# A change to a kernel

A Trainium2 kernel in Tile for eight cores. Each change is traced through the code before it is run; then its result is given, and at the end why.

## The inputs

From the reference program:

~~~python
kernel_name = 'mk_vit_tower_postln_d1_tok_img256_r4_0890c2'
~~~

The reference program's inputs, by name, type and shape, before any split over the cores:

~~~text
x: bfloat16 [128, 64, 64, 64]
L0_tok_ln_q_w: bfloat16 [64]
L0_tok_ln_q_b: bfloat16 [64]
L0_tok_Wq: bfloat16 [64, 64]
L0_tok_ln_kv_w: bfloat16 [64]
L0_tok_ln_kv_b: bfloat16 [64]
L0_tok_Wkv: bfloat16 [128, 64]
L0_tok_proj_w: bfloat16 [64, 64]
L0_tok_proj_b: bfloat16 [64]
L0_attn_w_qkv: bfloat16 [64, 192]
L0_attn_w_proj: bfloat16 [64, 64]
L0_attn_b_proj: bfloat16 [64]
L0_attn_slopes: bfloat16 [8]
L0_ffn_router_w: bfloat16 [8, 64]
L0_ffn_w1: bfloat16 [8, 64, 64]
L0_ffn_b1: bfloat16 [8, 64]
L0_ffn_w2: bfloat16 [8, 64, 64]
L0_ffn_b2: bfloat16 [8, 64]
~~~

## The kernel

This version passes the check below. Lines that stand in the diff are not repeated here, as marked.

~~~python
import concourse.bass as bass
import concourse.tile as tile
from concourse import mybir
F32 = mybir.dt.float32
BF = mybir.dt.bfloat16
AF = mybir.ActivationFunctionType
OP = mybir.AluOpType
AX = mybir.AxisListType
NPAIR = 8
EPS = 1e-5
def input_shard_spec():
    return {"x": (("core_a", "core_b", "hbm"), None, None, None)}
def kernel(tc, ins, outs):
    nc = tc.nc
    V, S, G, T, SY = nc.vector, nc.scalar, nc.gpsimd, nc.tensor, nc.sync
    x = ins["x"]
    out = outs[0]
# ... lines 18 to 35 stand in the diff
        G.memset(idf[:], 0.0)
        G.affine_select(out=idf[:], in_=idf[:], compare_op=OP.not_equal, fill=1.0, base=0,
                        pattern=[[-1, 128]], channel_multiplier=1)
        idb = C([128, 128], BF, "idb")
        V.tensor_copy(idb[:], idf[:])
        onesbd = C([128, 128], BF, "onesbd")
        G.memset(onesbd[:], 0.0)
        G.memset(onesbd[0:64, 0:64], 1.0 / 64)
        G.memset(onesbd[64:128, 64:128], 1.0 / 64)
        cbd = C([128, 128], F32, "cbd")
        V.tensor_sub(cbd[:], idf[:], onesbd[:])
        cbd_b = C([128, 128], BF, "cbd_b")
        V.tensor_copy(cbd_b[:], cbd[:])
        cbd2_b = C([128, 128], BF, "cbd2_b")
        V.tensor_scalar_mul(cbd2_b[:], cbd[:], 2.0)
        poolw = C([128, 128], BF, "poolw")
        V.tensor_scalar_mul(poolw[:], idf[:], 1.0 / 16)
        cdup = C([64, 128], F32, "cdup")
        V.tensor_copy(cdup[:, 0:64], cbd[0:64, 0:64])
        V.tensor_copy(cdup[:, 64:128], cbd[0:64, 0:64])
        hm16 = C([128, 16], F32, "hm16")
        G.memset(hm16[:], 1.0)
        G.affine_select(out=hm16[:], in_=hm16[:], compare_op=OP.is_ge, fill=0.0, base=0,
                        pattern=[[-8, 16]], channel_multiplier=1)
        G.affine_select(out=hm16[:], in_=hm16[:], compare_op=OP.is_ge, fill=0.0, base=7,
                        pattern=[[8, 16]], channel_multiplier=-1)
        hm8 = C([128, 8], F32, "hm8")
        V.tensor_add(hm8[:], hm16[:, 0:8], hm16[:, 8:16])
        hsw = C([128, 2, 32], BF, "hsw")
        G.memset(hsw[:], 0.0)
        stw = C([128, 2, 32], BF, "stw")
        G.memset(stw[:], 0.0)
        for hf in range(2):
# ... lines 69 to 84 stand in the diff
            t = C(shape, BF, name)
            (eng or S).dma_start(out=t[:], in_=ap)
            return t
        names = ["L0_tok_ln_q_w", "L0_tok_ln_q_b", "L0_tok_ln_kv_w", "L0_tok_ln_kv_b", "L0_tok_proj_b", "L0_attn_b_proj"]
        vecs = C([128, 6], BF, "vecs")
        b1raw = C([128, 4], BF, "b1raw")
        with nc.allow_non_contiguous_dma(reason="tiny vectors"):
            for i, nm in enumerate(names):
                for d in range(2):
                    S.dma_start(out=vecs[64 * d:64 * d + 64, i:i + 1], in_=ins[nm].rearrange("(p o) -> p o", o=1))
            S.dma_start(out=b1raw[:], in_=ins["L0_ffn_b1"].rearrange("(a b) f -> (b f) a", b=2))
        vf = C([128, 6], F32, "vf")
        V.tensor_copy(vf[:], vecs[:])
        b1 = C([128, 4], F32, "b1")
        V.tensor_copy(b1[:], b1raw[:])
        lnqw, lnqb, lnkw, lnkb, projb, bproj = [vf[:, i:i + 1] for i in range(6)]
        wkv = load(ins["L0_tok_Wkv"][:, :], [128, 64], "wkv")
        wq = load(ins["L0_tok_Wq"][:, :], [64, 64], "wq")
        prj = load(ins["L0_tok_proj_w"][:, :], [64, 64], "prj")
        wqkv = load(ins["L0_attn_w_qkv"][:, :], [64, 192], "wqkv")
        wpj = load(ins["L0_attn_w_proj"][:, :], [64, 64], "wpj")
        rw = load(ins["L0_ffn_router_w"][:, :], [8, 64], "rw")
        w1r = C([128, 8, 64], BF, "w1r")
        for d in range(2):
            S.dma_start(out=w1r[64 * d:64 * d + 64, :, :], in_=ins["L0_ffn_w1"].rearrange("e c f -> c e f"))
        w2r = C([128, 4, 64], BF, "w2r")
        S.dma_start(out=w2r[:], in_=ins["L0_ffn_w2"].rearrange("(a b) f c -> (b f) a c", b=2))
        b2r = load(ins["L0_ffn_b2"][:, :], [8, 64], "b2r")
        slop = C([128, 8], BF, "slop")
        S.dma_start(out=slop[:], in_=ins["L0_attn_slopes"].rearrange("(o h) -> o h", o=1).to_broadcast([128, 8]))
        nsl = C([128, 8], F32, "nsl")
        V.tensor_scalar_mul(nsl[:], slop[:], -1.0)
        def transpose_sb(src, rows, cols, name, dup=1):
            p = psA.tile([128, 128], BF, name="a", tag="a")
            T.transpose(p[0:cols, 0:rows], src, idb[0:rows, 0:rows])
            t = C([cols, dup * rows], F32, name)
            for d in range(dup):
                V.tensor_copy(t[:, d * rows:(d + 1) * rows], p[0:cols, 0:rows])
            return t
        def blockdiag(dst, ps, c0):
            G.memset(dst, 0.0)
            V.tensor_copy(dst[0:64, 0:64], ps[0:64, c0:c0 + 64])
            V.tensor_copy(dst[64:128, 64:128], ps[64:128, c0:c0 + 64])
        wkvT = transpose_sb(wkv[:], 128, 64, "wkvT")
        wkvTs = C([64, 128], F32, "wkvTs")
        V.tensor_scalar_mul(wkvTs[:], wkvT[:], lnkw[0:64])
        p = pa()
        T.matmul(p[:, 0:128], lhsT=cdup[:], rhs=wkvTs[:], start=True, stop=True)
# ... lines 133 to 139 stand in the diff
        p = pa()
        T.matmul(p[:, 0:64], lhsT=cdup[:], rhs=wqTs[:], start=True, stop=True)
        wq_bd = C([128, 128], BF, "wq_bd")
        blockdiag(wq_bd[:], p, 0)
        p = pa()
        T.matmul(p[:, 0:1], lhsT=wqT[:], rhs=lnqb[0:64], start=True, stop=True)
# ... lines 146 to 158 stand in the diff
        V.tensor_copy(wvTd[:, 64:128], wkvT[:, 64:128])
        T.matmul(p[:, 0:1], lhsT=wvTd[:], rhs=lnkb[0:64], start=True, stop=True)
        bv = C([128, 1], F32, "bv")
        V.tensor_copy(bv[:], p[:, 0:1])
        p = pa()
        T.matmul(p[:, 0:1], lhsT=prjT[:], rhs=bv[0:64], start=True, stop=True)
        cprj = C([128, 1], F32, "cprj")
        V.tensor_add(cprj[:], p[:, 0:1], projb)
        wf = C([64, 192], F32, "wf")
        V.tensor_copy(wf[:], wqkv[:])
        lq_bd = C([128, 128], BF, "lq_bd")
        lk_bd = C([128, 128], BF, "lk_bd")
        lkv_bd = C([128, 256], BF, "lkv_bd")
        p = pa()
        T.matmul(p[:, 0:192], lhsT=idup[:], rhs=wf[:], start=True, stop=True)
        blockdiag(lq_bd[:], p, 0)
# ... lines 175 to 188 stand in the diff
        p = pa()
# ... lines 190 to 223 stand in the diff
            V.tensor_copy(w1p[64 * d:64 * d + 64, d, :, :], w1r[64 * d:64 * d + 64].rearrange("p (a b) f -> p a (b f)", b=2))
        w2c = C([128, 4, 64], BF, "w2c")
        for a in range(4):
            p = psA.tile([128, 128], BF, name="a", tag="a")
            T.transpose(p[0:64, :], w2r[:, a, :], idb[:])
            w2T = C([64, 128], F32, "w2T%d" % a)
            V.tensor_copy(w2T[:], p[0:64, :])
            p2 = pa()
            T.matmul(p2[:, 0:64], lhsT=w2T[:], rhs=cdup[:, 0:64], start=True, stop=True)
            V.tensor_copy(w2c[:, a, :], p2[:, 0:64])
        rwT = transpose_sb(rw[:], 8, 64, "rwT")
        p = pa()
        T.matmul(p[:, 0:8], lhsT=idup[:], rhs=rwT[:], start=True, stop=True)
        rw_bd = C([128, 16], BF, "rw_bd")
        G.memset(rw_bd[:], 0.0)
        V.tensor_copy(rw_bd[0:64, 0:8], p[0:64, 0:8])
        V.tensor_copy(rw_bd[64:128, 8:16], p[64:128, 0:8])
        b2T = transpose_sb(b2r[:], 8, 64, "b2T")
        b2Td = C([64, 2, 16], F32, "b2Td")
        V.memset(b2Td[:], 0.0)
        V.tensor_copy(b2Td[:, 0, 0:8], b2T[:])
        V.tensor_copy(b2Td[:, 1, 8:16], b2T[:])
        b2c = C([16, 2, 64], BF, "b2c")
        for d in range(2):
# ... lines 248 to 483 stand in the diff
~~~

## The check

Each version is built for the chip and then run in the instruction-level simulator with its race detector on. The run must end, and the outputs must be finite and agree with the reference within bounds. A version can fail by a data race, a semaphore race, a deadlock, NaN or inf, wrong values, a read of memory that it has not written, or a refusal by the build. The simulator fills memory that was never written with NaN and refuses most reads of bytes that still belong to an earlier tile. Tile gives a tile its slot at its first write; tiles of one tag take their slots in the order in which the code first writes them, while other ready work may be reordered; a deadlock over slots is found when the kernel is built.

## Change 1, to the kernel above

~~~diff
--- before.py
+++ after.py
@@ -18,18 +18,18 @@
     from contextlib import ExitStack
     with ExitStack() as es:
         cst = es.enter_context(tc.tile_pool(name="cst", bufs=1))
-        xp = es.enter_context(tc.tile_pool(name="xp", bufs=3))
+        xp = es.enter_context(tc.tile_pool(name="xp", bufs=4))
         wk = es.enter_context(tc.tile_pool(name="wk", bufs=2))
         ch = es.enter_context(tc.tile_pool(name="ch", bufs=4))
-        psA = es.enter_context(tc.tile_pool(name="psA", bufs=4, space=bass.MemoryType.PSUM))
+        dr = es.enter_context(tc.tile_pool(name="dr", bufs=2, space=bass.MemoryType.DRAM))
+        psA = es.enter_context(tc.tile_pool(name="psA", bufs=3, space=bass.MemoryType.PSUM))
         psB = es.enter_context(tc.tile_pool(name="psB", bufs=2, space=bass.MemoryType.PSUM))
-        psC = es.enter_context(tc.tile_pool(name="psC", bufs=2, space=bass.MemoryType.PSUM))
+        psH = es.enter_context(tc.tile_pool(name="psH", bufs=1, space=bass.MemoryType.PSUM))
+        psY = es.enter_context(tc.tile_pool(name="psY", bufs=1, space=bass.MemoryType.PSUM))
         def pa(name="a", dt=F32, n=512):
             return psA.tile([128, n], dt, name=name, tag="a")
         def pb(name="b"):
             return psB.tile([128, 512], F32, name=name, tag="b")
-        def pc(name="c"):
-            return psC.tile([128, 512], F32, name=name, tag="c")
         def C(shape, dt, name):
             return cst.tile(shape, dt, name=name)
         idf = C([128, 128], F32, "idf")
@@ -69,16 +69,6 @@
             V.tensor_copy(hsw[:, hf, 16 * hf:16 * hf + 16], hm16[:])
             G.memset(stw[0:64, hf, 16 * hf:16 * hf + 8], 1.0 / 64)
             G.memset(stw[64:128, hf, 16 * hf + 8:16 * hf + 16], 1.0 / 64)
-        bcw = C([128, 2, 128], BF, "bcw")
-        for hf in range(2):
-            tmp = C([128, 4, 32], BF, "bct%d" % hf)
-            V.memset(tmp[:], 0.0)
-            V.tensor_copy(tmp[:, :, 16 * hf:16 * hf + 16], hm16[:].unsqueeze(1).to_broadcast([128, 4, 16]))
-            p = psA.tile([128, 128], BF, name="a", tag="a")
-            T.transpose(p[:], tmp[:].rearrange("p a b -> p (a b)"), idb[:])
-            V.tensor_copy(bcw[:, hf, :], p[:])
-        hmfull = C([128, 8, 256], BF, "hmfull")
-        V.tensor_copy(hmfull[:], hm8[:].unsqueeze(2).to_broadcast([128, 8, 256]))
         hbd = C([128, 128], F32, "hbd")
         V.tensor_copy(hbd[:].rearrange("p (a d) -> p a d", d=8), hm16[:].unsqueeze(2).to_broadcast([128, 16, 8]))
         def load(ap, shape, name, eng=None):
@@ -133,7 +123,10 @@
         wk_bd = C([128, 128], BF, "wk_bd")
         blockdiag(wk_bd[:], p, 0)
         wv_bd = C([128, 128], BF, "wv_bd")
-        blockdiag(wv_bd[:], p, 64)
+        G.memset(wv_bd[:], 0.0)
+        wvv = wv_bd[:].rearrange("p (d i h) -> p i h d", i=2, h=8)
+        for d in range(2):
+            V.tensor_copy(wvv[64 * d:64 * d + 64, d, :, :], p[64 * d:64 * d + 64, 64:128].rearrange("p (h d) -> p h d", d=8))
         wqT = transpose_sb(wq[:], 64, 64, "wqT", dup=2)
         wqTs = C([64, 64], F32, "wqTs")
         V.tensor_scalar(wqTs[:], wqT[:, 0:64], lnqw[0:64], 0.125, op0=OP.mult, op1=OP.mult)
@@ -146,13 +139,20 @@
         bq = C([128, 1], F32, "bq")
         V.tensor_scalar_mul(bq[:], p[:, 0:1], 0.125)
         prjT = transpose_sb(prj[:], 64, 64, "prjT", dup=2)
+        perm = C([64, 128], F32, "perm")
+        V.tensor_copy(perm[:].rearrange("p (d i h) -> p i h d", i=2, h=8),
+                      idf[0:64, 0:64].rearrange("p (h d) -> p h d", d=8).unsqueeze(1).to_broadcast([64, 2, 8, 8]))
+        imk = C([128, 2], F32, "imk")
+        for d in range(2):
+            V.tensor_reduce(out=imk[:, d:d + 1], in_=hm16[:].rearrange("p (a i) -> p i a", i=2)[:, d, :], axis=AX.X, op=OP.add)
         prj_bd = C([128, 128], BF, "prj_bd")
         p = pa()
         idup = C([64, 128], F32, "idup")
         V.tensor_copy(idup[:, 0:64], idf[0:64, 0:64])
         V.tensor_copy(idup[:, 64:128], idf[0:64, 0:64])
-        T.matmul(p[:, 0:64], lhsT=idup[:], rhs=prjT[:, 0:64], start=True, stop=True)
-        blockdiag(prj_bd[:], p, 0)
+        T.matmul(p[:, 0:64], lhsT=perm[:], rhs=prjT[:, 0:64], start=True, stop=True)
+        for d in range(2):
+            V.tensor_scalar_mul(prj_bd[:, 64 * d:64 * d + 64], p[:, 0:64], imk[:, d:d + 1])
         p = pa()
         wvTd = C([64, 128], F32, "wvTd")
         V.tensor_copy(wvTd[:, 0:64], wkvT[:, 64:128])
@@ -175,14 +175,22 @@
         blockdiag(lk_bd[:], p, 64)
         V.tensor_copy(lkv_bd[:, 0:128], lk_bd[:])
         blockdiag(lkv_bd[:, 128:256], p, 128)
+        lqh = C([128, 8, 128], BF, "lqh")
+        hcol = C([128, 8, 128], BF, "hcol")
+        G.memset(hcol[:], 1.0)
+        for pat, bs, in (([[-1, 8], [0, 2], [1, 8], [0, 8]], 0),):
+            G.affine_select(out=hcol[:], in_=hcol[:], compare_op=OP.is_equal, fill=0.0, base=bs, pattern=pat, channel_multiplier=0)
+        V.tensor_mul(lqh[:], lq_bd[:].unsqueeze(1).to_broadcast([128, 8, 128]), hcol[:])
         wvT = transpose_sb(wqkv[:, 128:192], 64, 64, "lwvT", dup=2)
         wpjT = transpose_sb(wpj[:], 64, 64, "wpjT", dup=2)
         p = pa()
         T.matmul(p[:, 0:64], lhsT=wpjT[:], rhs=cdup[:, 0:64], start=True, stop=True)
         wpc = C([128, 64], F32, "wpc")
         V.tensor_copy(wpc[:], p[:, 0:64])
-        wpc_b = C([128, 64], BF, "wpc_b")
-        V.tensor_copy(wpc_b[:], wpc[:])
+        wpc_bd = C([128, 128], BF, "wpc_bd")
+        G.memset(wpc_bd[:], 0.0)
+        for d in range(2):
+            V.tensor_copy(wpc_bd[64 * d:64 * d + 64, 64 * d:64 * d + 64], wpc[64 * d:64 * d + 64, :])
         wpm = C([64, 8, 64], F32, "wpm")
         for h in range(8):
             V.tensor_scalar_mul(wpm[:, h, :], wpc[0:64, :], hm8[0:64, h:h + 1])
@@ -190,34 +198,40 @@
         T.matmul(p[:], lhsT=wvT[:], rhs=wpm[:].rearrange("p a b -> p (a b)"), start=True, stop=True)
         mp = C([128, 512], BF, "mp")
         V.tensor_copy(mp[:], p[:])
-        p = pa()
-        T.matmul(p[:, 0:1], lhsT=cdup[:], rhs=bproj[0:64], start=True, stop=True)
         SC = 8.0 ** -0.5
-        dif = C([128, 128], F32, "dif")
-        G.iota(dif[:], pattern=[[1, 128]], base=0, channel_multiplier=-1, allow_small_or_imprecise_dtypes=True)
-        V.tensor_scalar_max(dif[:], dif[:], 0.0)
-        lm = C([128, 8, 128], F32, "lm")
+        jm = C([128, 1], F32, "jm")
+        G.iota(jm[0:64], pattern=[[0, 1]], base=0, channel_multiplier=1, allow_small_or_imprecise_dtypes=True)
+        G.iota(jm[64:128], pattern=[[0, 1]], base=0, channel_multiplier=1, allow_small_or_imprecise_dtypes=True)
+        irow = C([128, 64], F32, "irow")
+        G.iota(irow[:], pattern=[[1, 64]], base=0, channel_multiplier=0, allow_small_or_imprecise_dtypes=True)
+        dif = C([128, 64], F32, "dif")
+        V.tensor_scalar(dif[:], irow[:], jm[:], 0.0, op0=OP.subtract, op1=OP.max)
+        lm = C([128, 8, 64], F32, "lm")
         for h in range(8):
             S.activation(lm[:, h, :], dif[:], AF.Exp, scale=nsl[:, h:h + 1])
         V.tensor_scalar_mul(lm[:], lm[:], SC)
-        G.affine_select(out=lm[:], in_=lm[:], compare_op=OP.is_ge, fill=0.0, base=0,
-                        pattern=[[0, 8], [1, 128]], channel_multiplier=-1)
+        for d in range(2):
+            G.affine_select(out=lm[64 * d:64 * d + 64], in_=lm[64 * d:64 * d + 64], compare_op=OP.is_ge, fill=0.0, base=0,
+                            pattern=[[0, 8], [1, 64]], channel_multiplier=-1)
         nslp = C([128, 1], F32, "nslp")
         ntmp = C([128, 8], F32, "ntmp")
         V.tensor_mul(ntmp[:], nsl[:], hm8[:])
         V.tensor_reduce(out=nslp[:], in_=ntmp[:], axis=AX.X, op=OP.add)
-        irow = C([128, 128], F32, "irow")
-        G.iota(irow[:], pattern=[[1, 128]], base=0, channel_multiplier=0, allow_small_or_imprecise_dtypes=True)
-        qdt = C([128, 128], F32, "qdt")
+        qdt = C([128, 64], F32, "qdt")
         S.activation(qdt[:], irow[:], AF.Exp, scale=nslp[:])
         V.tensor_scalar_mul(qdt[:], qdt[:], SC)
-        icol = C([128, 1], F32, "icol")
-        G.iota(icol[:], pattern=[[0, 1]], base=128, channel_multiplier=-1, allow_small_or_imprecise_dtypes=True)
-        kdt = C([128, 8], F32, "kdt")
-        S.activation(kdt[:], nsl[:], AF.Exp, scale=icol[:])
-        kdf = C([128, 2, 8, 8], F32, "kdf")
-        for d in range(2):
-            V.tensor_copy(kdf[:, d, :, :], kdt[:].unsqueeze(2).to_broadcast([128, 8, 8]))
+        icol = C([128, 4], F32, "icol")
+        for k, b0 in enumerate((64, 128, 192, 64)):
+            G.iota(icol[:, k:k + 1], pattern=[[0, 1]], base=b0, channel_multiplier=-1, allow_small_or_imprecise_dtypes=True)
+        V.tensor_scalar_max(icol[:], icol[:], 0.0)
+        kdt = C([128, 4, 8], F32, "kdt")
+        for k in range(4):
+            S.activation(kdt[:, k, :], nsl[:], AF.Exp, scale=icol[:, k:k + 1])
+        G.memset(kdt[64:128, 0, :], 0.0)
+        G.memset(kdt[64:128, 3, :], 0.0)
+        kdf = C([128, 4, 16, 8], F32, "kdf")
+        for d in range(2):
+            V.tensor_copy(kdf[:, :, 8 * d:8 * d + 8, :], kdt[:].unsqueeze(3).to_broadcast([128, 4, 8, 8]))
         w1p = C([128, 2, 4, 128], BF, "w1p")
         G.memset(w1p[:], 0.0)
         for d in range(2):
@@ -248,236 +262,320 @@
             p = pa()
             T.matmul(p[0:16, 0:64], lhsT=b2Td[:, d, :], rhs=cdup[:, 0:64], start=True, stop=True)
             V.tensor_copy(b2c[:, d, :], p[0:16, 0:64])
-        ebw = C([16, 2, 4, 2, 64], BF, "ebw")
-        G.memset(ebw[:], 1.0)
-        G.affine_select(out=ebw[:], in_=ebw[:], compare_op=OP.is_equal, fill=0.0, base=0,
-                        pattern=[[-8, 2], [-2, 4], [-1, 2], [0, 64]], channel_multiplier=1)
-        mine = C([128, 16, 128], BF, "mine")
         epsc = C([128, 1], F32, "epsc")
         V.memset(epsc[:], EPS)
+        LNEXP = "natural_log_exp_and_others"
+        xts, sqs, abcs, hps, h2s, cbs = {}, {}, {}, {}, {}, {}
         def rsqrt(out_, in_, tmp, scale=1.0):
             S.activation(tmp, in_, AF.Ln, bias=epsc[:], scale=scale)
             S.activation(out_, tmp, AF.Exp, scale=-0.5)
-        for pr in range(NPAIR):
-            xt = xp.tile([128, 4096], BF, name="xt", tag="xt")
+        def XV(t):
+            return t[:].rearrange("p (ph i pw j) -> p i j ph pw", ph=16, i=4, pw=16, j=4)
+        def gL(pr):
+            xt = xp.tile([128, 4096], BF, name="xt", tag="xt", bufs=3)
             SY.dma_start(out=xt[:], in_=x[2 * pr:2 * pr + 2].rearrange("b c h w -> (b c) (h w)"))
-            xv = xt[:].rearrange("p (ph i pw j) -> p i j ph pw", ph=16, i=4, pw=16, j=4)
-            sq = wk.tile([128, 4096], BF, name="sq", tag="sq")
-            S.activation(sq[:], xt[:], AF.Square)
-            sv = sq[:].rearrange("p (ph i pw j) -> p i j ph pw", ph=16, i=4, pw=16, j=4)
-            pool_ps = pc("pool")
+            sq = xp.tile([128, 4096], BF, name="sq", tag="sq", bufs=2)
+            xts[pr], sqs[pr] = xt, sq
+            for k in range(4):
+                sl = slice(1024 * k, 1024 * k + 1024)
+                G.tensor_mul(sq[:, sl], xt[:, sl], xt[:, sl])
+                yield
+        def chunkmm(dst, lhsT, src, j, first=True, last=True):
+            for i in range(4):
+                T.matmul(dst[:, i * 128:(i + 1) * 128], lhsT=lhsT, rhs=src[:, i, :, 2 * j:2 * j + 2, :],
+                         start=(first and i == 0), stop=(last and i == 3), skip_group_check=True)
+        def gA(pr):
+            xv, sv = XV(xts[pr]), XV(sqs[pr])
+            h_ps = psH.tile([128, 512], F32, name="h", tag="h")
+            hps[pr] = h_ps
             for n in range(16):
-                T.matmul(pool_ps[:, 0:256], lhsT=poolw[:], rhs=xv[:, n // 4, n % 4, :, :], start=(n == 0), stop=(n == 15))
-            pool_f = wk.tile([128, 256], F32, name="pool_f")
-            V.tensor_scalar_add(pool_f[:], pool_ps[:, 0:256], cprj[:])
+                T.matmul(h_ps[:, 0:256], lhsT=poolw[:], rhs=xv[:, n // 4, n % 4, :, :], start=(n == 0), stop=False, skip_group_check=True)
             pool_b = wk.tile([128, 256], BF, name="pool_b")
-            S.copy(pool_b[:], pool_ps[:, 0:256])
-            qst = pc("qst")
+            S.copy(pool_b[:], h_ps[:, 0:256])
+            yield
+            qst = pa("qst")
             T.matmul(qst[:, 0:256], lhsT=cbd_b[:], rhs=pool_b[:], start=True, stop=True)
             qsq = wk.tile([128, 256], BF, name="qsq")
             S.activation(qsq[:], qst[:, 0:256], AF.Square)
-            qvp = pc("qvp")
+            qvp = pa("qvp")
             T.matmul(qvp[:, 0:256], lhsT=onesbd[:], rhs=qsq[:], start=True, stop=True)
             T.matmul(qvp[:, 256:512], lhsT=wq_bd[:], rhs=pool_b[:], start=True, stop=True)
-            qrs = wk.tile([128, 256], F32, name="qrs")
+            qrs = wk.tile([128, 256], F32, name="qrs", bufs=1)
             rsqrt(qrs[:], qvp[:, 0:256], qrs[:])
-            qn = wk.tile([128, 256], F32, name="qn")
+            qn = wk.tile([128, 256], F32, name="qn", bufs=1)
             V.tensor_mul(qn[:], qvp[:, 256:512], qrs[:])
             qb = wk.tile([128, 256], BF, name="qb")
             V.tensor_scalar_add(qb[:], qn[:], bq[:])
+            yield
             mean_ps = pb("mean")
             ex2_ps = pb("ex2")
-            for (dst, src) in ((mean_ps, xv), (ex2_ps, sv)):
-                for j in range(8):
+            for (dst, src, w) in ((mean_ps, xv, stw), (ex2_ps, sv, stw)):
+                for hf in range(2):
                     for i in range(4):
-                        T.matmul(dst[32 * (j % 4):32 * (j % 4) + 32, i * 128:(i + 1) * 128],
-                                 lhsT=stw[:, j // 4, :], rhs=src[:, i, :, 2 * j:2 * j + 2, :],
-                                 start=(j // 4 == 0 and i == 0), stop=(j // 4 == 1 and i == 3), skip_group_check=True)
-            msq = wk.tile([128, 512], F32, name="msq")
+                        for g in range(4):
+                            j = 4 * hf + g
+                            T.matmul(dst[32 * g:32 * g + 32, i * 128:(i + 1) * 128],
+                                     lhsT=w[:, hf, :], rhs=src[:, i, :, 2 * j:2 * j + 2, :],
+                                     start=(hf == 0 and i == 0), stop=(hf == 1 and i == 3), skip_group_check=True)
+                yield
+            msq = wk.tile([128, 512], F32, name="msq", bufs=1)
             S.activation(msq[:], mean_ps[:], AF.Square)
             var = wk.tile([128, 512], F32, name="var")
             V.tensor_sub(var[:], ex2_ps[:], msq[:])
             rst = wk.tile([128, 512], F32, name="rst")
             rsqrt(rst[:], var[:], var[:])
+            yield
             s_ps = pb("s")
-            vs = []
             for j in range(8):
                 kp = pa("kp")
-                for i in range(4):
-                    T.matmul(kp[:, i * 128:(i + 1) * 128], lhsT=wk_bd[:], rhs=xv[:, i, :, 2 * j:2 * j + 2, :],
-                             start=(i == 0), stop=(i == 3), skip_group_check=True)
+                chunkmm(kp, wk_bd[:], xv, j)
                 pkq = ch.tile([128, 16, 32], BF, name="pkq")
                 V.tensor_mul(pkq[:], kp[:].rearrange("p (n q) -> p n q", n=16),
                              qb[:, 32 * j:32 * j + 32].unsqueeze(1).to_broadcast([128, 16, 32]))
                 T.matmul(s_ps[32 * (j % 4):32 * (j % 4) + 32, :], lhsT=hsw[:, j // 4, :],
                          rhs=pkq[:].rearrange("p n q -> p (n q)"), start=(j // 4 == 0), stop=(j // 4 == 1), skip_group_check=True)
-                vp = pa("vp")
-                for i in range(4):
-                    T.matmul(vp[:, i * 128:(i + 1) * 128], lhsT=wv_bd[:], rhs=xv[:, i, :, 2 * j:2 * j + 2, :],
-                             start=(i == 0), stop=(i == 3), skip_group_check=True)
-                vb = ch.tile([128, 512], BF, name="vb", tag="vb", bufs=10)
-                S.copy(vb[:], vp[:])
-                vs.append(vb)
-            ss = wk.tile([128, 512], BF, name="ss")
-            V.tensor_mul(ss[:], s_ps[:], rst[:])
+                yield
+            ss = wk.tile([128, 16, 32], BF, name="ss")
+            V.tensor_mul(ss[:].rearrange("p n q -> p (n q)"), s_ps[:], rst[:])
             mx = wk.tile([128, 32], BF, name="mx")
-            V.tensor_reduce(out=mx[:], in_=ss[:].rearrange("p (n q) -> p q n", n=16), axis=AX.X, op=OP.max)
-            sd = wk.tile([128, 512], BF, name="sd")
-            V.tensor_sub(sd[:].rearrange("p (n q) -> p n q", n=16), ss[:].rearrange("p (n q) -> p n q", n=16),
-                         mx[:].unsqueeze(1).to_broadcast([128, 16, 32]))
-            ee = wk.tile([128, 512], BF, name="ee")
+            V.tensor_reduce(out=mx[:], in_=ss[:].rearrange("p n q -> p q n"), axis=AX.X, op=OP.max)
+            sd = wk.tile([128, 16, 32], BF, name="sd")
+            V.tensor_sub(sd[:], ss[:], mx[:].unsqueeze(1).to_broadcast([128, 16, 32]))
+            yield
+            ee = wk.tile([128, 16, 32], BF, name="ee")
             S.activation(ee[:], sd[:], AF.Exp)
             sm = wk.tile([128, 32], F32, name="sm")
-            V.tensor_reduce(out=sm[:], in_=ee[:].rearrange("p (n q) -> p q n", n=16), axis=AX.X, op=OP.add)
+            V.tensor_reduce(out=sm[:], in_=ee[:].rearrange("p n q -> p q n"), axis=AX.X, op=OP.add)
             rs = wk.tile([128, 32], F32, name="rs")
             V.reciprocal(rs[:], sm[:])
-            er = wk.tile([128, 512], F32, name="er")
-            G.tensor_mul(er[:], ee[:], rst[:])
-            aw = wk.tile([128, 512], BF, name="aw")
-            G.tensor_mul(aw[:].rearrange("p (n q) -> p n q", n=16), er[:].rearrange("p (n q) -> p n q", n=16),
-                         rs[:].unsqueeze(1).to_broadcast([128, 16, 32]))
-            h_ps = pc("h")
+            er = wk.tile([128, 16, 32], F32, name="er", bufs=1)
+            G.tensor_mul(er[:].rearrange("p n q -> p (n q)"), ee[:].rearrange("p n q -> p (n q)"), rst[:])
+            aw = wk.tile([128, 16, 32], BF, name="aw")
+            G.tensor_mul(aw[:], er[:], rs[:].unsqueeze(1).to_broadcast([128, 16, 32]))
+            awd = dr.tile([128, 512], BF, name="awd")
+            SY.dma_start(out=awd[:], in_=aw[:].rearrange("p n q -> p (n q)"))
+            abc = wk.tile([128, 8, 512], BF, name="abc")
+            src = awd[:].rearrange("(a i) t -> i a t", i=16)
+            for d in range(8):
+                SY.dma_start(out=abc[16 * d:16 * d + 16, :, :], in_=src)
+            abcs[pr] = abc
+            yield
+        def gB(pr):
+            xv, abc, h_ps = XV(xts[pr]), abcs[pr], hps[pr]
+            av = wk.tile([128, 8, 16, 32], BF, name="av", bufs=1)
             for j in range(8):
-                g = j % 4
-                bp = pa("bp")
-                T.matmul(bp[:], lhsT=bcw[32 * g:32 * g + 32, j // 4, :], rhs=aw[32 * g:32 * g + 32, :], start=True, stop=True)
-                av = ch.tile([128, 16, 32], BF, name="av")
-                V.tensor_mul(av[:].rearrange("p n q -> p (n q)"), bp[:], vs[j][:])
-                for n in range(16):
-                    T.matmul(h_ps[:, 32 * j:32 * j + 32], lhsT=prj_bd[:], rhs=av[:, n, :], start=(j == 0 and n == 0),
-                             stop=(j == 7 and n == 15), skip_group_check=True)
-            hf_ = wk.tile([128, 256], F32, name="hf")
-            V.tensor_add(hf_[:], h_ps[:, 0:256], pool_f[:])
+                vp = pa("vp")
+                chunkmm(vp, wv_bd[:], xv, j)
+                V.tensor_mul(av[:, j, :, :].rearrange("p n q -> p (n q)"), vp[:], abc[:, (j % 4) * 2 + j // 4, :])
+                yield
+            for n in range(16):
+                T.matmul(h_ps[:, 0:256].rearrange("p (j q) -> p j q", j=8), lhsT=prj_bd[:], rhs=av[:, :, n, :], start=False,
+                         stop=(n == 15), skip_group_check=True)
             hhi = wk.tile([128, 256], BF, name="hhi")
-            S.copy(hhi[:], hf_[:])
+            S.activation(hhi[:], h_ps[:, 0:256], AF.Identity, bias=cprj[:])
             hlo = wk.tile([128, 256], BF, name="hlo")
-            V.scalar_tensor_tensor(hlo[:], in0=hf_[:], scalar=bproj, in1=hhi[:], op0=OP.add, op1=OP.subtract)
+            V.scalar_tensor_tensor(hlo[:], in0=h_ps[:, 0:256], scalar=cpb[:], in1=hhi[:], op0=OP.add, op1=OP.subtract)
+            yield
             qk_ps = pa("qk")
             T.matmul(qk_ps[:, 0:256], lhsT=lq_bd[:], rhs=hhi[:], start=True, stop=True)
             T.matmul(qk_ps[:, 256:512], lhsT=lk_bd[:], rhs=hhi[:], start=True, stop=True)
-            lqk = wk.tile([128, 512], BF, name="lqk")
-            S.copy(lqk[:], qk_ps[:])
-            qdc = wk.tile([128, 128], BF, name="qdc")
-            V.tensor_mul(qdc[:], lqk[:, 128:256], qdt[:])
-            qbd = wk.tile([128, 8, 256], BF, name="qbd")
-            V.tensor_mul(qbd[:], lqk[:, 0:256].unsqueeze(1).to_broadcast([128, 8, 256]), hmfull[:])
+            lk = wk.tile([128, 256], BF, name="lk")
+            S.copy(lk[:], qk_ps[:, 256:512])
+            qdc = wk.tile([128, 3, 64], BF, name="qdc")
+            V.tensor_mul(qdc[:], qk_ps[:, 64:256].rearrange("p (b i) -> p b i", b=3), qdt[:].unsqueeze(1).to_broadcast([128, 3, 64]))
+            yield
             kv_ps = pa("kvp")
-            T.matmul(kv_ps[:, 0:256], lhsT=hhi[:, 0:128], rhs=lkv_bd[:], start=True, stop=True)
-            kdc = wk.tile([128, 128], BF, name="kdc")
-            V.tensor_mul(kdc[:], kv_ps[:, 0:128], kdf[:].rearrange("p a b c -> p (a b c)"))
-            vtk = wk.tile([128, 128], BF, name="vtk")
-            S.copy(vtk[:], kv_ps[:, 128:256])
+            for c in range(2):
+                T.matmul(kv_ps[:, 256 * c:256 * c + 256], lhsT=hhi[:, 128 * c:128 * c + 128], rhs=lkv_bd[:], start=True, stop=True)
+            vtk = wk.tile([128, 2, 128], BF, name="vtk")
+            S.copy(vtk[:], kv_ps[:].rearrange("p (c k) -> p c k", c=2)[:, :, 128:256])
+            kdc = wk.tile([128, 4, 128], BF, name="kdc")
+            V.tensor_mul(kdc[:, 0:3, :], kv_ps[:, 0:128].unsqueeze(1).to_broadcast([128, 3, 128]),
+                         kdf[:, 0:3].rearrange("p k a d -> p k (a d)"))
+            V.tensor_mul(kdc[:, 3, :], kv_ps[:, 256:384], kdf[:, 3].rearrange("p a d -> p (a d)"))
+            yield
             st_ps = pa("st")
-            T.matmul(st_ps[:, 0:128], lhsT=vtk[:], rhs=kdc[:], start=True, stop=True)
-            stm = wk.tile([128, 128], BF, name="stm")
-            V.tensor_mul(stm[:], st_ps[:, 0:128], hbd[:])
+            T.matmul(st_ps[:, 0:384], lhsT=vtk[:, 0, :], rhs=kdc[:, 0:3, :].rearrange("p a b -> p (a b)"), start=True, stop=False, skip_group_check=True)
+            T.matmul(st_ps[:, 256:384], lhsT=vtk[:, 1, :], rhs=kdc[:, 3, :], start=False, stop=True, skip_group_check=True)
+            stm = wk.tile([128, 3, 128], BF, name="stm")
+            V.tensor_mul(stm[:], st_ps[:, 0:384].rearrange("p (b k) -> p b k", b=3), hbd[:].unsqueeze(1).to_broadcast([128, 3, 128]))
             sp_ps = pa("sp")
-            T.matmul(sp_ps[:, 0:64], lhsT=stm[:], rhs=wpc_b[:], start=True, stop=True)
-            spb = wk.tile([128, 128], BF, name="spb")
-            V.memset(spb[:], 0.0)
-            V.tensor_copy(spb[0:64, 0:64], sp_ps[0:64, 0:64])
-            V.tensor_copy(spb[64:128, 64:128], sp_ps[64:128, 0:64])
-            y_ps = pc("y")
-            T.matmul(y_ps[:, 0:256], lhsT=cbd_b[:], rhs=hhi[:], start=True, stop=False, skip_group_check=True)
-            T.matmul(y_ps[:, 0:256], lhsT=cbd_b[:], rhs=hlo[:], start=False, stop=False, skip_group_check=True)
-            T.matmul(y_ps[:, 128:256], lhsT=spb[:], rhs=qdc[:], start=False, stop=False, skip_group_check=True)
-            for im in range(2):
-                r0 = 64 * im
-                for c in range(2):
-                    t0 = 128 * c
+            for b in range(3):
+                T.matmul(sp_ps[:, 128 * b:128 * b + 128], lhsT=stm[:, b, :], rhs=wpc_bd[:], start=True, stop=True)
+            spb = wk.tile([128, 3, 128], BF, name="spb")
+            S.copy(spb[:].rearrange("p a b -> p (a b)"), sp_ps[:, 0:384])
+            yield
+            qbd = wk.tile([128, 8, 256], BF, name="qbd", bufs=1)
+            for hg in range(4):
+                qp = pa("qp")
+                for k in range(2):
+                    T.matmul(qp[:, 256 * k:256 * k + 256], lhsT=lqh[:, 2 * hg + k, :], rhs=hhi[:], start=True, stop=True)
+                S.copy(qbd[:, 2 * hg:2 * hg + 2, :].rearrange("p a b -> p (a b)"), qp[:])
+                yield
+            y = psY.tile([128, 2, 512], F32, name="y", tag="y")
+            for par in range(2):
+                for k, src in enumerate((hhi, hlo)):
+                    T.matmul(y[:, par, 0:128].rearrange("p (b i) -> p b i", b=2), lhsT=cbd_b[:],
+                             rhs=src[:].rearrange("p (b e i) -> p e b i", b=2, e=2)[:, par, :, :], start=(k == 0), stop=False, skip_group_check=True)
+            for b in range(1, 4):
+                T.matmul(y[:, b % 2, 64 * (b // 2):64 * (b // 2) + 64], lhsT=spb[:, b - 1, :], rhs=qdc[:, b - 1, :],
+                         start=False, stop=False, skip_group_check=True)
+            for c in range(2):
+                for im in range(2):
+                    r0 = 64 * im
                     vq_ps = pa("vq")
-                    T.matmul(vq_ps[:], lhsT=hhi[r0:r0 + 64, t0:t0 + 128], rhs=mp[r0:r0 + 64, :], start=True, stop=True)
+                    T.matmul(vq_ps[:], lhsT=hhi[r0:r0 + 64, 128 * c:128 * c + 128], rhs=mp[r0:r0 + 64, :], start=True, stop=True)
                     vq = ch.tile([128, 512], BF, name="vq")
                     S.copy(vq[:], vq_ps[:])
-                    for hg in range(2):
-                        sc_ps = pa("sc")
-                        T.matmul(sc_ps[:], lhsT=lqk[r0:r0 + 64, 256 + t0:256 + t0 + 128],
-                                 rhs=qbd[r0:r0 + 64, 4 * hg:4 * hg + 4, t0:t0 + 128], start=True, stop=True)
-                        pm = ch.tile([128, 4, 128], BF, name="pm")
-                        V.tensor_mul(pm[:].rearrange("p a b -> p (a b)"), sc_ps[:], lm[:, 4 * hg:4 * hg + 4, :].rearrange("p a b -> p (a b)"))
-                        for hh in range(4):
-                            h = 4 * hg + hh
-                            T.matmul(y_ps[r0:r0 + 64, t0:t0 + 128], lhsT=vq[:, 64 * h:64 * h + 64], rhs=pm[:, hh, :],
-                                     start=False, stop=(h == 7 and c == 1), skip_group_check=True)
-            ysq = wk.tile([128, 256], BF, name="ysq")
-            S.activation(ysq[:], y_ps[:, 0:256], AF.Square)
-            yv = pc("yv")
-            T.matmul(yv[:, 0:256], lhsT=onesbd[:], rhs=ysq[:], start=True, stop=True)
-            yrs = wk.tile([128, 256], F32, name="yrs")
-            rsqrt(yrs[:], yv[:, 0:256], yrs[:])
-            h2 = wk.tile([128, 256], F32, name="h2")
-            V.tensor_mul(h2[:], y_ps[:, 0:256], yrs[:])
-            h2h = wk.tile([128, 256], BF, name="h2h")
-            S.copy(h2h[:], h2[:])
-            h2l = wk.tile([128, 256], BF, name="h2l")
-            V.tensor_sub(h2l[:], h2[:], h2h[:])
-            lg_ps = pc("lg")
-            for t in range(2):
-                for k, src in enumerate((h2h, h2l)):
-                    T.matmul(lg_ps[:, 16 * t:16 * t + 16], lhsT=src[:].rearrange("p (q t) -> p t q", t=2)[:, t, :], rhs=rw_bd[:],
-                             start=(t == 0 and k == 0), stop=(t == 1 and k == 1), skip_group_check=True)
-            lg = wk.tile([128, 4, 8], F32, name="lg")
-            V.tensor_copy(lg[:].rearrange("p a b -> p (a b)"), lg_ps[:, 0:32])
-            m8 = wk.tile([128, 4, 8], F32, name="m8")
-            for a in range(4):
+                    sc_ps = pa("sc")
+                    for e in range(2):
+                        b0 = 128 * c + 64 * e
+                        T.matmul(sc_ps[64 * e:64 * e + 64, :], lhsT=lk[r0:r0 + 64, b0:b0 + 64],
+                                 rhs=qbd[r0:r0 + 64, :, b0:b0 + 64], start=True, stop=True)
+                    pm = ch.tile([128, 8, 64], BF, name="pm")
+                    V.tensor_mul(pm[:].rearrange("p a b -> p (a b)"), sc_ps[:], lm[:].rearrange("p a b -> p (a b)"))
+                    for h in range(8):
+                        for e in range(2):
+                            T.matmul(y[r0:r0 + 64, e, 64 * c:64 * c + 64], lhsT=vq[64 * e:64 * e + 64, 64 * h:64 * h + 64],
+                                     rhs=pm[64 * e:64 * e + 64, h, :], start=False, stop=(h == 7 and c == 1), skip_group_check=True)
+                    yield
+            yc = y[:, :, 0:128]
+            ysq = wk.tile([128, 2, 128], BF, name="ysq")
+            S.activation(ysq[:], yc, AF.Square)
+            yv = pa("yv")
+            T.matmul(yv[:, 0:256], lhsT=onesbd[:], rhs=ysq[:].rearrange("p a b -> p (a b)"), start=True, stop=True)
+            yrs = wk.tile([128, 2, 128], F32, name="yrs")
+            rsqrt(yrs[:].rearrange("p a b -> p (a b)"), yv[:, 0:256], yrs[:].rearrange("p a b -> p (a b)"))
+            yield
+            h2 = wk.tile([128, 2, 2, 64], F32, name="h2", bufs=1)
+            V.tensor_mul(h2[:].rearrange("p b e i -> p e b i"), yc.rearrange("p e (b i) -> p e b i", b=2),
+                         yrs[:].rearrange("p e (b i) -> p e b i", b=2))
+            h2f = h2[:].rearrange("p b e i -> p (b e i)")
+            h2h = wk.tile([128, 256], BF, name="h2h", bufs=4)
+            S.copy(h2h[:], h2f)
+            h2l = wk.tile([128, 256], BF, name="h2l", bufs=4)
+            V.tensor_sub(h2l[:], h2f, h2h[:])
+            h2s[pr] = (h2h, h2l)
+            yield
+        def TQ(t):
+            return t[:].rearrange("p (q t) -> p t q", t=2)
+        def gR(u):
+            lg_ps = pa("lg")
+            for k2 in range(2):
+                for t in range(2):
+                    for k, src in enumerate(h2s[2 * u + k2]):
+                        c0 = 32 * k2 + 16 * t
+                        T.matmul(lg_ps[:, c0:c0 + 16], lhsT=TQ(src)[:, t, :], rhs=rw_bd[:],
+                                 start=(c0 == 0 and k == 0), stop=(k2 == 1 and t == 1 and k == 1), skip_group_check=True)
+            lg = wk.tile([128, 8, 8], F32, name="lg")
+            V.tensor_copy(lg[:].rearrange("p a b -> p (a b)"), lg_ps[:, 0:64])
+            m8 = wk.tile([128, 8, 8], F32, name="m8")
+            for a in range(8):
                 V.max(out=m8[:, a, :], in_=lg[:, a, :])
-            sel = wk.tile([128, 4, 8], F32, name="sel")
-            V.tensor_tensor(sel[:], lg[:], m8[:, :, 1:2].to_broadcast([128, 4, 8]), op=OP.is_ge)
-            ld = wk.tile([128, 4, 8], F32, name="ld")
-            V.tensor_sub(ld[:], lg[:], m8[:, :, 0:1].to_broadcast([128, 4, 8]))
-            le = wk.tile([128, 4, 8], F32, name="le")
+            sel = wk.tile([128, 8, 8], F32, name="sel")
+            V.tensor_tensor(sel[:], lg[:], m8[:, :, 1:2].to_broadcast([128, 8, 8]), op=OP.is_ge)
+            ld = wk.tile([128, 8, 8], F32, name="ld")
+            V.tensor_sub(ld[:], lg[:], m8[:, :, 0:1].to_broadcast([128, 8, 8]))
+            yield
+            le = wk.tile([128, 8, 8], F32, name="le")
             S.activation(le[:], ld[:], AF.Exp)
-            z = wk.tile([128, 4], F32, name="z")
+            z = wk.tile([128, 8], F32, name="z")
             V.tensor_reduce(out=z[:], in_=le[:], axis=AX.X, op=OP.add)
-            V.tensor_mul(le[:], le[:], sel[:])
-            den = wk.tile([128, 4], F32, name="den")
-            V.tensor_reduce(out=den[:], in_=le[:], axis=AX.X, op=OP.add)
+            lt = wk.tile([128, 8, 8], F32, name="lt")
+            V.tensor_mul(lt[:], le[:], sel[:])
+            den = wk.tile([128, 8], F32, name="den")
+            V.tensor_reduce(out=den[:], in_=lt[:], axis=AX.X, op=OP.add)
             V.scalar_tensor_tensor(den[:], in0=z[:], scalar=1e-12, in1=den[:], op0=OP.mult, op1=OP.max)
             V.reciprocal(den[:], den[:])
-            cw = wk.tile([128, 4, 8], BF, name="cw")
-            V.tensor_mul(cw[:], le[:], den[:].unsqueeze(2).to_broadcast([128, 4, 8]))
-            ct = wk.tile([16, 2, 128], BF, name="ct")
-            for t in range(2):
-                cp = psA.tile([128, 128], BF, name="a", tag="a")
-                T.transpose(cp[0:16, :], cw[:].rearrange("p (t i) e -> p t (i e)", t=2)[:, t, :], idb[:])
-                V.tensor_copy(ct[:, t, :], cp[0:16, :])
-            o_ps = pc("o")
-            for t in range(2):
-                for k, src in enumerate((h2h, h2l)):
-                    T.matmul(o_ps[:, 128 * t:128 * t + 128], lhsT=src[:].rearrange("p (q t) -> p t q", t=2)[:, t, :], rhs=cbd2_b[:],
-                             start=(t == 0 and k == 0), stop=False, skip_group_check=True)
-                T.matmul(o_ps[:, 128 * t:128 * t + 128], lhsT=ct[:, t, :], rhs=b2c[:].rearrange("p a b -> p (a b)"),
-                         start=False, stop=False, skip_group_check=True)
+            cw = wk.tile([128, 8, 8], BF, name="cw")
+            V.tensor_mul(cw[:], lt[:], den[:].unsqueeze(2).to_broadcast([128, 8, 8]))
+            ct = wk.tile([16, 4, 128], BF, name="ct")
+            cp = psA.tile([128, 4, 128], BF, name="cp", tag="a")
+            for k in range(4):
+                T.transpose(cp[0:16, k, :], cw[:].rearrange("p (k i) e -> p k (i e)", k=4)[:, k, :], idb[:])
+            V.tensor_copy(ct[:], cp[0:16])
+            ctd = dr.tile([16, 512], BF, name="ctd")
+            SY.dma_start(out=ctd[:], in_=ct[:].rearrange("p k q -> p (k q)"))
+            cb = wk.tile([128, 4, 2, 512], BF, name="cb", bufs=1)
+            srcv = ctd[:].rearrange("(i a b) n -> b a i n", i=2, a=4)
+            for e2 in range(2):
+                for im in range(2):
+                    SY.dma_start(out=cb[64 * e2:64 * e2 + 64, :, im, :], in_=srcv[e2, :, im, :].unsqueeze(0).to_broadcast([64, 4, 512]))
+            cbs[u] = (ct, cb)
+            yield
+        def gC(u):
+            ct, cb = cbs[u]
+            o = psY.tile([128, 2, 512], F32, name="o", tag="y")
+            for k2 in range(2):
+                h2h, h2l = h2s[2 * u + k2]
+                for t in range(2):
+                    ob = o[:, k2, 128 * t:128 * t + 128]
+                    for k, src in enumerate((h2h, h2l)):
+                        T.matmul(ob, lhsT=TQ(src)[:, t, :], rhs=cbd2_b[:], start=(t == 0 and k == 0), stop=False, skip_group_check=True)
+                    T.matmul(ob, lhsT=ct[:, 2 * k2 + t, :], rhs=b2c[:].rearrange("p a b -> p (a b)"), start=False, stop=False, skip_group_check=True)
+            S.preload_act_table(AF.Gelu)
             for a in range(4):
-                hp = pa("hp")
-                for im in range(2):
-                    T.matmul(hp[:, 256 * im:256 * im + 256], lhsT=w1p[:, im, a, :],
-                             rhs=h2h[:].rearrange("p (q t) -> p t q", t=2), start=(im == 0), stop=(im == 1), skip_group_check=True)
-                cb_ps = pa("cb")
-                for im in range(2):
-                    T.matmul(cb_ps[:, 256 * im:256 * im + 256], lhsT=ebw[:, im, a, :, :].rearrange("p a b -> p (a b)"),
-                             rhs=ct[:].rearrange("p t q -> p (t q)"), start=(im == 0), stop=(im == 1), skip_group_check=True)
-                ge = ch.tile([128, 512], BF, name="ge")
-                S.activation(ge[:], hp[:], AF.Gelu, bias=b1[:, a:a + 1])
-                gc = ch.tile([128, 2, 2, 128], BF, name="gc")
-                V.tensor_mul(gc[:].rearrange("p a b c -> p (a b c)"), cb_ps[:], ge[:])
-                for im in range(2):
-                    for t in range(2):
-                        T.matmul(o_ps[:, 128 * t + 64 * im:128 * t + 64 * im + 64], lhsT=gc[:, im, t, :], rhs=w2c[:, a, :],
-                                 start=False, stop=(a == 3), skip_group_check=True)
-            osq = wk.tile([128, 256], F32, name="osq")
-            S.activation(osq[:], o_ps[:, 0:256], AF.Square)
-            ov = wk.tile([128, 4], F32, name="ov")
-            V.tensor_reduce(out=ov[:], in_=osq[:].rearrange("p (g c) -> p g c", c=64), axis=AX.X, op=OP.add)
+                for k2 in range(2):
+                    h2h, h2l = h2s[2 * u + k2]
+                    hp = pa("hp")
+                    for im in range(2):
+                        T.matmul(hp[:, 256 * im:256 * im + 256], lhsT=w1p[:, im, a, :], rhs=TQ(h2h), start=True, stop=True)
+                    ge = ch.tile([128, 2, 256], BF, name="ge")
+                    S.activation(ge[:].rearrange("p a b -> p (a b)"), hp[:], AF.Gelu, bias=b1[:, a:a + 1])
+                    gc = ch.tile([128, 2, 2, 128], BF, name="gc")
+                    (V if u == 3 else G).tensor_mul(gc[:].rearrange("p i t q -> p i (t q)"), ge[:], cb[:, a, :, 256 * k2:256 * k2 + 256])
+                    for im in range(2):
+                        for t in range(2):
+                            T.matmul(o[:, k2, 128 * t + 64 * im:128 * t + 64 * im + 64], lhsT=gc[:, im, t, :], rhs=w2c[:, a, :],
+                                     start=False, stop=(a == 3), skip_group_check=True)
+                yield
+            S.preload_act_table_set(LNEXP)
+            osq = wk.tile([128, 2, 256], F32, name="osq", bufs=1)
+            S.activation(osq[:], o[:, :, 0:256], AF.Square)
+            ov = wk.tile([128, 8], F32, name="ov")
+            V.tensor_reduce(out=ov[:], in_=osq[:].rearrange("p k (g c) -> p (k g) c", c=64), axis=AX.X, op=OP.add)
             rsqrt(ov[:], ov[:], ov[:], scale=1.0 / 64)
-            V.tensor_mul(mine[:, 2 * pr:2 * pr + 2, :].rearrange("p i (t c) -> p t i c", t=2),
-                         o_ps[:, 0:256].rearrange("p (t i c) -> p t i c", t=2, i=2),
-                         ov[:].rearrange("p (t i) -> p t i", t=2).unsqueeze(3).to_broadcast([128, 2, 2, 64]))
-        every = C([128, 8, 16 * 128], BF, "every")
-        with tc.collective(replica_groups=[list(range(8))], shared_outs=[every[:]], sems=1) as cc:
-            (recv,) = cc.sems
-            cc.remote_dma_broadcast_einops(every[:], mine[:].rearrange("p a b -> p (a b)"), remote_sem=recv, repeat="R p f -> S p R f")
-            cc.wait_inc(recv, 16, acquire=[every[:]])
-        ov_ = out.rearrange("i (p t) c -> p i (t c)", t=2)
-        for r in range(8):
-            (SY if r % 2 else S).dma_start(out=ov_[:, 16 * r:16 * r + 16, :], in_=every[:, r, :].rearrange("p (a b) -> p a b", b=128))
+            mine = wk.tile([128, 4, 128], BF, name="mine")
+            for k2 in range(2):
+                V.tensor_mul(mine[:, 2 * k2:2 * k2 + 2, :].rearrange("p i (t c) -> p t i c", t=2),
+                             o[:, k2, 0:256].rearrange("p (t i c) -> p t i c", t=2, i=2),
+                             ov[:, 4 * k2:4 * k2 + 4].rearrange("p (t i) -> p t i", t=2).unsqueeze(3).to_broadcast([128, 2, 2, 64]))
+            yield
+            every = wk.tile([128, 8, 4, 128], BF, name="every")
+            with tc.collective(replica_groups=[list(range(8))], shared_outs=[every[:]], sems=1) as cc:
+                (recv,) = cc.sems
+                cc.remote_dma_broadcast_einops(every[:].rearrange("p r a b -> p r (a b)"), mine[:].rearrange("p a b -> p (a b)"),
+                                               remote_sem=recv, repeat="R p f -> S p R f")
+                cc.wait_inc(recv, 16, acquire=[every[:]])
+            ovw = out.rearrange("(r s i) (p t) c -> s r p i (t c)", r=8, s=4, t=2)
+            for r in range(8):
+                (SY if r % 2 or u < 3 else S).dma_start(out=ovw[u, r], in_=every[:, r, :, :])
+            yield
+        def seq(*gs):
+            for g in gs:
+                yield from g
+        def merge(*gs):
+            gs = list(gs)
+            while gs:
+                for g in list(gs):
+                    try:
+                        next(g)
+                    except StopIteration:
+                        gs.remove(g)
+        cpb = C([128, 1], F32, "cpb")
+        V.tensor_add(cpb[:], cprj[:], bproj)
+        with tc.manual_schedule(engines={mybir.EngineType.Activation}):
+            S.preload_act_table_set(LNEXP)
+            merge(gL(0))
+            for t in range(NPAIR + 1):
+                gs = []
+                if t < NPAIR:
+                    gs.append(gA(t))
+                if t + 1 < NPAIR:
+                    gs.append(gL(t + 1))
+                if t >= 1:
+                    gs.append(gB(t - 1))
+                if t >= 3 and t % 2 == 1:
+                    gs.append(seq(gR((t - 3) // 2), gC((t - 3) // 2)))
+                merge(*gs)
+            merge(seq(gR(3), gC(3)))
~~~

### Trace

1. Hunks in order.
- Pools: `xp` 3→4, new DRAM pool `dr`, `psA` 4→3, `psC` replaced by `psH` (bufs=1) and `psY` (bufs=1).
- `bcw`, `hmfull` and helper `pc` removed.
- `wv_bd` columns are reordered to (d i h); `perm`, `imk` and a new `prj_bd` follow that order.
- `lqh`, `hcol`, `wpc_bd` added; `wpc_b` removed.
- Decay tables `dif`, `lm`, `qdt`, `icol`, `kdt`, `kdf` rebuilt for 64-token blocks.
- Main loop split into generators `gL`, `gA`, `gB`, `gR`, `gC`, interleaved by `merge`, with Activation under `manual_schedule`. PSUM tags touched: "a" (3 slots), "b" (2), "h" (1), "y" (1); new too are the DRAM tiles `awd`, `ctd`.
- The collective moves into `gC`, with an `every` of 4 images per core.

2. PSUM space. `psA` takes 3 banks, `psB` 2, `psH` 1 ([128,512] F32 is 2 KiB). `psY` takes 2 ([128,2,512] F32 is 4 KiB). The total is 8, which equals the eight banks per partition that the Trainium skill gives under "PSUM — Partial Sum Buffer". It fits, with no spare bank.

3. `wv_bd` and `prj_bd`. Output column d*16+i*8+h of `wv_bd` takes rows 64i.. only and source column h*8+d. `perm` has the same "(d i h)" layout, so prj row (d,i,h) is source row h*8+d. `imk[:, d]` sums `hm16` over even or odd columns. `hm16[p,k]` is 1 for p//8==k, so the parity of p//8 is i, which selects the image. Rows and columns agree. Closed.

4. `abc`. `aw` rows are 32g+16hf+k, with k over (i,h). The view "(a i) t -> i a t" gives [16,8,512] with a=2g+hf, and `gB` reads index `(j % 4) * 2 + j // 4`. For j=5, g=1 and hf=1, giving 3 both ways. Each of 8 copies fills partitions 16d..16d+15, matching (d i h). `awd` is written by the DMA before, on the same tile, so Tile orders the pair. Closed.

5. Accumulation groups. `mean_ps` starts once per 32-partition quadrant, at hf==0 and i==0, with later columns finding cleared bits. `st_ps` starts over 0:384 and then adds into 256:384. `sp_ps` opens three groups on disjoint columns without later adding. In `y`, each parity bank starts once, at k==0. The matmuls of `vq` and `pm` with K rows 64e go to bank e of `y`, so row tiles 0 and 64 do not write one bank there. In `sc_ps`, e is a column position and r0 the row tile, fixed per tile. Closed.

6. Operand legality. The new `G.tensor_mul` lines (`sq`, `er`, `aw`, `gc`) read SBUF only. `h2` takes one PSUM input (`yc`) and one SBUF input (`yrs`). `V.scalar_tensor_tensor(hlo...)` has one PSUM tensor and SBUF `cpb`, written before `merge` runs. `cp` is a BF transpose output of even, unit-step runs. `cb` destination [64,4,512] matches the broadcast source. No refusal shows.

7. Slot lifetimes in SBUF. At step t, `xt` of t-1, t and t+1 are alive: three, with `bufs=3`. `sq` of t and t+1: two, with `bufs=2`. `h2h` at t=5: pairs 2 and 3 are read by `gR(1)`/`gC(1)` and pair 4 is written: three of four. These close by the counts.

8. Slot lifetime of `h`. `gA(pr)` opens it: `h_ps = psH.tile([128, 512], F32, name="h", tag="h")`, first written by the pooling matmuls with `start=(n == 0)`. `hps[pr]` hands it to `gB(pr)`, which runs one step later. There it receives the `prj_bd` matmuls with `start=False` and is read by `S.activation(hhi[:], h_ps[:, 0:256], ...)` and by `hlo`. So `h(pr)` lives from step pr into step pr+1. Does `h(t)` start while `h(t-1)` lives, on one slot?

9. Step t=0: `gs` = gA(0), gL(1). `h(0)` is written and `pool_b(0)` copied; nothing else claims the slot. It remains in use because `gB(0)` has not yet been written out.

10. Step t=1: `gs.append(gA(t))` precedes `gs.append(gB(t - 1))`, so `merge` advances gA(1), gL(2), gB(0) in turn.
- Round 1: gA(1) writes the `h(1)` matmuls and `S.copy(pool_b[:], h_ps[:, 0:256])`; gB(0) writes `vp` j=0 and its product.
- Round 2: gA(1) writes `qst = pa("qst")` with `rhs=pool_b[:]`, then `qvp`; gB(0) writes `vp` j=1.
- Rounds 3 to 8: gB(0) writes `vp` j=2 to 7.
- Round 9: gB(0) writes the 16 `prj_bd` matmuls on `h(0)`, `hhi(0)` and `hlo(0)`.
So the last accesses of `h(0)` are written eight rounds after the first write of `h(1)`.

11. Could reordering save it? Tile may run other ready PE work first, so `h(1)`'s matmuls could wait while gB(0) goes ahead. The test is whether gB(0) can reach round 9 without `h(1)`. `vp` j=1 has tag "a", as does `qst(1)`, and `qst(1)` comes earlier in the code; tiles of one tag are first written in code order. So `vp` j=1 waits for the first write of `qst(1)`.
- `qst(1)` needs `pool_b(1)`, which needs `h(1)`.
- `h(1)` needs the only "h" slot, which needs every access of `h(0)` done.
- Those include the `prj_bd` matmuls, which read `av[:, :, n, :]` over all j, hence `vp` j=1 to 7.
- `vp` j=1 waits for `qst(1)`.
That is a closed cycle, and the three "a" slots do not matter: the order of first writes makes it.

12. A second chain closes on Activation. Taking `manual_schedule` for that engine as code order, `pool_b(1)` (round 1) stands before `hhi(0)` (round 9), while `h(1)` waits for `hhi(0)` to let the slot go. The cycle of step 11 does not need that reading.

13. Could `h(0)` be released early, after `pool_b(0)`? No: `hps[pr]` names the same tile, and a release depends on all of its accessors, gB's included.

14. Remaining places. "y" has one slot: `o` of gC is first written in round 3 of its sequence and finishes before gB writes `y`, about round 17, so its order is consistent. "b" holds `mean`, `ex2`, then `s`, released in order. The collective and `every` (bufs=2) lie after t=1 in any case.

15. Weighing. Values, shapes and bank count held where traced. The fault is one "h" slot for two overlapping lifetimes, on every schedule, first met at t=1. The forecast is a slot deadlock found when the kernel is built.

Verdict before the run: it deadlocks (chance of passing: 4 in 100).

### Result

The version deadlocked.

~~~text
concourse.bass_interp.DeadlockException: Deadlock detected!
Tile xt_1093 (needed by I-1094, InstDMACopy from kernel.py::276) is waiting for a slot of tag 'xt' (without tag= or offset=, a tile's tag is its name) of pool 'xp' (bufs=3); all of that tag's slots are held by xt_424, xt_450, xt_655.
Tile h_636 (needed by I-637, InstMatmult from kernel.py::292) is waiting for a slot of tag 'h' (without tag= or offset=, a tile's tag is its name) of pool 'psH' (bufs=1); all of that tag's slots are held by h_431.
If the tiles on a line above must be live at the same time, raise bufs= for their tag or give some of them another tag.
Core 0, ins I-638, InstMatmult from kernel.py::292 deadlocked waiting for instruction I-637, InstMatmult from kernel.py::292 to start in instruction I-638
Core 0, ins I-639, InstMatmult from kernel.py::292 deadlocked waiting for instruction I-638, InstMatmult from kernel.py::292 to start in instruction I-639
Core 0, ins I-647, InstMatmult from kernel.py::292 deadlocked waiting for instruction I-646, InstMatmult from kernels/tile_own_c
~~~

## Trying a fix

Step 11 of the trace found this: `h_636` is `h(1)`, and `h_431` is `h(0)`, holding the one `psH` slot. `xt_1093` is a consequence. A repair needs two "h" slots; the ninth bank comes from `psA`, whose tiles finish within one generator step. The message is cut.

~~~diff
--- before.py
+++ after.py
@@ -23,7 +23,7 @@
         ch = es.enter_context(tc.tile_pool(name="ch", bufs=4))
         dr = es.enter_context(tc.tile_pool(name="dr", bufs=2, space=bass.MemoryType.DRAM))
-        psA = es.enter_context(tc.tile_pool(name="psA", bufs=3, space=bass.MemoryType.PSUM))
+        psA = es.enter_context(tc.tile_pool(name="psA", bufs=2, space=bass.MemoryType.PSUM))
         psB = es.enter_context(tc.tile_pool(name="psB", bufs=2, space=bass.MemoryType.PSUM))
-        psH = es.enter_context(tc.tile_pool(name="psH", bufs=1, space=bass.MemoryType.PSUM))
+        psH = es.enter_context(tc.tile_pool(name="psH", bufs=2, space=bass.MemoryType.PSUM))
         psY = es.enter_context(tc.tile_pool(name="psY", bufs=1, space=bass.MemoryType.PSUM))
         def pa(name="a", dt=F32, n=512):
~~~

`h(t)` now takes the slot left by `h(t-2)`, whose last reads are written in step t-1, so code order is itself a workable schedule. PSUM totals 2 + 2 + 2 + 2 = 8 banks. With two "a" slots every tile is still read out before its generator yields, and "y" keeps its order. The main risk is a fault in values or in the per-pair collective that the deadlock hid; it weighs moderately. Chance of passing: 77 in 100.

The patched version passed the check.

The run confirms that a second "h" slot ends the deadlock and that nothing hidden behind it fails the check; the patched version was not run on a chip. It cures the fault. It gives up one "a" bank, so fewer "a" tiles can overlap.

"A repair needs two "h" slots" is too strong: the older kernel's `pool_f` in SBUF also keeps lifetimes apart. "per-pair collective" is wrong: `gC(u)` sends four images, two pairs.

## Why change 1 failed

The deciding rules are those of the check: a slot is given at first write, in code order within a tag. A tile gives its slot back only after all of its accessors, those in a later generator included. Before the change, `pool_f` carried the pooled sum in SBUF, and one trip of the loop wrote and read out each `h` before the next trip began.

On a chip. The build stops while the instructions are being ordered, so no program exists and nothing reaches a chip.

The trace in hindsight. The first forecast was right. Steps 8 to 11 decided it: one "h" slot, a lifetime spanning two steps of the loop, and `gA(t)` written before `gB(t - 1)`. The message confirms the slot and its holder; step 11's inner chain through `qst` and tag "a" fits the code but is not named in the printed part of the message.

The runs do not test step 11's remark that the number of "a" slots does not matter to its cycle. The patched version has a second "h" slot, so its pass shows only that two "a" slots are enough once that cycle is gone.

Step 14 holds for "y": `gR` yields twice, so `o` is first written in round 3, and `gB` yields 16 times before `y`, in round 17. Step 7's `xt` count of three holds too; `xt` kept its three slots in the patched version.

To carry over. When a loop is split into interleaved stages, check for each tile handed from one stage to a later trip whether its tag has a slot for the next trip's tile, whose first write may come before the older tile's last use in code order.
